# Relation-mean stage: a third PSUM bank for two-tile units, and a later split of the last weight chunk

A Trainium2 kernel in raw Bass, reviewed for correctness before it was run.

## The reference

~~~python
import numpy as np
import jax
import jax.numpy as jnp
def _softmax(x, axis=-1):
    return jax.nn.softmax(x, axis=axis)
def _gelu(x):
    return jax.nn.gelu(x, approximate=True)
def _silu(x):
    return jax.nn.silu(x)
def _sigmoid(x):
    return jax.nn.sigmoid(x)
def _layernorm(x, axis=-1, eps=1e-05):
    m = jnp.mean(x, axis=axis, keepdims=True)
    v = jnp.var(x, axis=axis, keepdims=True)
    return (x - m) / jnp.sqrt(v + eps)
def _scatter_add(tgt, idx, src, axis=0):
    return tgt.at[idx].add(src)
def _segment_sum(src, seg, n):
    return jax.ops.segment_sum(src, seg, n)
kernel_name = 'mk_gnn_preln_d4_gnn_r16_659530'
def setup_inputs(seed: int=0):
    np.random.seed(seed)
    _w = jnp.asarray
    def _rec_inputs():
        import jax
        import jax.numpy as jnp
        _gk = jax.random.key(seed)
        x = -0.0001126 + 1 * jax.random.normal(jax.random.fold_in(_gk, 1), (625, 768), jnp.float32)
        _s = jax.random.randint(jax.random.fold_in(_gk, 2), (5000,), 0, 625, jnp.int32)
        _d = jax.random.randint(jax.random.fold_in(_gk, 3), (5000,), 0, 625, jnp.int32)
        _loop = jnp.arange(625, dtype=jnp.int32)
        src = jnp.concatenate([_s, _d, _loop])
        dst = jnp.concatenate([_d, _s, _loop])
        _o = jnp.argsort(dst, stable=True)
        src = src[_o]
        dst = dst[_o]
        edge_type_3 = jax.random.randint(jax.random.fold_in(_gk, 12), (10625,), 0, 3, jnp.int32)
        edge_type_34 = jax.random.randint(jax.random.fold_in(_gk, 13), (10625,), 0, 34, jnp.int32)
        node_type_3 = jax.random.randint(jax.random.fold_in(_gk, 14), (625,), 0, 3, jnp.int32)
        return (x, src, dst, edge_type_3, edge_type_34, node_type_3)
    x, src, dst, edge_type_3, edge_type_34, node_type_3 = _rec_inputs()
    def _L0_gnn_setup():
        import jax, jax.numpy as jnp
        import numpy as np
        N_NODES = 625
        N_EDGES = 6250
        N_REL = 34
        DIM = 768
        def _graph_encoder(x, edge_index, edge_type, W_rel, W_root, b_rgcn, W_gcn, b_gcn):
            n = x.shape[0]
            src, dst = (edge_index[0], edge_index[1])
            ones = jnp.ones((src.shape[0],), dtype=x.dtype)
            seg = edge_type * n + dst
            agg = jax.ops.segment_sum(x[src], seg, num_segments=N_REL * n)
            cnt = jax.ops.segment_sum(ones, seg, num_segments=N_REL * n)
            mean = agg.reshape(N_REL, n, -1) / jnp.maximum(cnt, 1.0).reshape(N_REL, n, 1)
            h1 = jnp.einsum('rni,rio->no', mean, W_rel) + x @ W_root + b_rgcn
            xw = h1 @ W_gcn
            deg = jax.ops.segment_sum(ones, dst, num_segments=n) + 1.0
            dinv = jax.lax.rsqrt(deg)
            norm = dinv[src] * dinv[dst]
            out = jax.ops.segment_sum(xw[src] * norm[:, None], dst, num_segments=n)
            out = out + xw * (dinv * dinv)[:, None]
            return out + b_gcn
        key = jax.random.key(seed)
        ks = jax.random.split(key, 6)
        scale = 1.0 / np.sqrt(DIM)
        x = jax.random.normal(ks[0], (N_NODES, DIM), dtype=jnp.float32)
        edge_index = jax.random.randint(ks[1], (2, N_EDGES), 0, N_NODES, dtype=jnp.int32)
        edge_type = jax.random.randint(ks[2], (N_EDGES,), 0, N_REL, dtype=jnp.int32)
        W_rel = jax.random.normal(ks[3], (N_REL, DIM, DIM), dtype=jnp.float32) * scale
        W_root = jax.random.normal(ks[4], (DIM, DIM), dtype=jnp.float32) * scale
        b_rgcn = jnp.zeros((DIM,), dtype=jnp.float32)
        W_gcn = jax.random.normal(ks[5], (DIM, DIM), dtype=jnp.float32) * scale
        b_gcn = jnp.zeros((DIM,), dtype=jnp.float32)
        return {'x': x, 'edge_index': edge_index, 'edge_type': edge_type, 'W_rel': W_rel, 'W_root': W_root, 'b_rgcn': b_rgcn, 'W_gcn': W_gcn, 'b_gcn': b_gcn}
    _L0_gnn_all = _L0_gnn_setup()
    _L0_gnn_in = {k: v for k, v in _L0_gnn_all.items() if k in ('W_rel', 'W_root', 'b_rgcn', 'W_gcn', 'b_gcn')}
    del _L0_gnn_all
    def _L1_gnn_setup():
        import jax, jax.numpy as jnp
        import numpy as np
        N_NODES = 625
        D = 768
        N_EDGES = 10000
        def gcn_conv(x, W, b, src, dst, n_nodes):
            h = x @ W
            deg = jax.ops.segment_sum(jnp.ones_like(dst, dtype=h.dtype), dst, num_segments=n_nodes)
            dinv = jnp.where(deg > 0, jax.lax.rsqrt(deg), 0.0)
            norm = dinv[src] * dinv[dst]
            msgs = h[src] * norm[:, None]
            out = jax.ops.segment_sum(msgs, dst, num_segments=n_nodes)
            return out + b
        def add_self_loops(edge_index, n_nodes):
            loop = jnp.arange(n_nodes, dtype=edge_index.dtype)
            src = jnp.concatenate([edge_index[0], loop])
            dst = jnp.concatenate([edge_index[1], loop])
            return (src, dst)
        key = jax.random.key(seed)
        k1, k2, k3, k4 = jax.random.split(key, 4)
        x = jax.random.normal(k1, (N_NODES, D), dtype=jnp.float32)
        edge_index = jax.random.randint(k2, (2, N_EDGES), 0, N_NODES, dtype=jnp.int32)
        glorot = float(np.sqrt(6.0 / (D + D)))
        W1 = jax.random.uniform(k3, (D, D), jnp.float32, -glorot, glorot)
        W2 = jax.random.uniform(k4, (D, D), jnp.float32, -glorot, glorot)
        b1 = jnp.zeros((D,), jnp.float32)
        b2 = jnp.zeros((D,), jnp.float32)
        return {'x': x, 'W1': W1, 'b1': b1, 'W2': W2, 'b2': b2, 'edge_index': edge_index}
    _L1_gnn_all = _L1_gnn_setup()
    _L1_gnn_in = {k: v for k, v in _L1_gnn_all.items() if k in ('W1', 'b1', 'W2', 'b2')}
    del _L1_gnn_all
    def _L2_gnn_setup():
        import jax, jax.numpy as jnp
        import numpy as np
        NUM_NODES = 625
        NUM_EDGES = 10000
        IN_CH = 768
        TYPE_DIM = 128
        HID = 768
        OUT = 768
        NUM_REL = 3
        NUM_NODE_TYPE = 3
        def _glorot(key, shape):
            fan_in, fan_out = (shape[-2], shape[-1])
            lim = (6.0 / (fan_in + fan_out)) ** 0.5
            return jax.random.uniform(key, shape, jnp.float32, -lim, lim)
        def rgcn_conv(h, src, dst, edge_type, w_rel, w_root, bias):
            num_nodes = h.shape[0]
            xw = jnp.einsum('nd,rde->rne', h, w_rel)
            msg = xw[edge_type, src]
            onehot = jax.nn.one_hot(edge_type, NUM_REL, dtype=h.dtype)
            count = jax.ops.segment_sum(onehot, dst, num_segments=num_nodes)
            inv = jnp.where(count > 0, 1.0 / jnp.maximum(count, 1.0), 0.0)
            msg = msg * inv[dst, edge_type][:, None]
            agg = jax.ops.segment_sum(msg, dst, num_segments=num_nodes)
            return agg + h @ w_root + bias
        key = jax.random.key(seed)
        ks = jax.random.split(key, 16)
        d1 = IN_CH + TYPE_DIM
        inp = {'x': jax.random.normal(ks[0], (NUM_NODES, IN_CH), jnp.float32), 'node_type': jax.random.randint(ks[1], (NUM_NODES,), 0, NUM_NODE_TYPE, jnp.int32), 'edge_index': jax.random.randint(ks[2], (2, NUM_EDGES), 0, NUM_NODES, jnp.int32), 'edge_type': jax.random.randint(ks[3], (NUM_EDGES,), 0, NUM_REL, jnp.int32), 'node_emb': jax.random.normal(ks[4], (NUM_NODE_TYPE, TYPE_DIM), jnp.float32), 'w_rel1': _glorot(ks[5], (NUM_REL, d1, d1)), 'w_root1': _glorot(ks[6], (d1, d1)), 'b1': jnp.zeros((d1,), jnp.float32), 'w_rel2': _glorot(ks[7], (NUM_REL, d1, HID)), 'w_root2': _glorot(ks[8], (d1, HID)), 'b2': jnp.zeros((HID,), jnp.float32), 'w_rel3': _glorot(ks[9], (NUM_REL, HID, OUT)), 'w_root3': _glorot(ks[10], (HID, OUT)), 'b3': jnp.zeros((OUT,), jnp.float32)}
        return inp
    _L2_gnn_all = _L2_gnn_setup()
    _L2_gnn_in = {k: v for k, v in _L2_gnn_all.items() if k in ('node_emb', 'w_rel1', 'w_root1', 'b1', 'w_rel2', 'w_root2', 'b2', 'w_rel3', 'w_root3', 'b3')}
    del _L2_gnn_all
    def _L3_gnn_setup():
        import jax, jax.numpy as jnp
        import numpy as np
        N_NODES = 625
        N_EDGES = 6250
        DIM = 768
        key = jax.random.key(seed)
        k1, k2, k3, k4 = jax.random.split(key, 4)
        x = jax.random.normal(k1, (N_NODES, DIM), dtype=jnp.float32)
        edge_index = jax.random.randint(k2, (2, N_EDGES), 0, N_NODES, dtype=jnp.int32)
        W = jax.random.normal(k3, (DIM, DIM), dtype=jnp.float32) / np.sqrt(DIM)
        b = jnp.zeros((DIM,), dtype=jnp.float32)
        return {'x': x, 'edge_index': edge_index, 'W': W, 'b': b}
    _L3_gnn_all = _L3_gnn_setup()
    _L3_gnn_in = {k: v for k, v in _L3_gnn_all.items() if k in ('W', 'b')}
    del _L3_gnn_all
    return {'x': x, 'src': src, 'dst': dst, 'edge_type_3': edge_type_3, 'edge_type_34': edge_type_34, 'node_type_3': node_type_3, 'L0_gnn_W_rel': _L0_gnn_in['W_rel'], 'L0_gnn_W_root': _L0_gnn_in['W_root'], 'L0_gnn_b_rgcn': _L0_gnn_in['b_rgcn'], 'L0_gnn_W_gcn': _L0_gnn_in['W_gcn'], 'L0_gnn_b_gcn': _L0_gnn_in['b_gcn'], 'L1_gnn_W1': _L1_gnn_in['W1'], 'L1_gnn_b1': _L1_gnn_in['b1'], 'L1_gnn_W2': _L1_gnn_in['W2'], 'L1_gnn_b2': _L1_gnn_in['b2'], 'L2_gnn_node_emb': _L2_gnn_in['node_emb'], 'L2_gnn_w_rel1': _L2_gnn_in['w_rel1'], 'L2_gnn_w_root1': _L2_gnn_in['w_root1'], 'L2_gnn_b1': _L2_gnn_in['b1'], 'L2_gnn_w_rel2': _L2_gnn_in['w_rel2'], 'L2_gnn_w_root2': _L2_gnn_in['w_root2'], 'L2_gnn_b2': _L2_gnn_in['b2'], 'L2_gnn_w_rel3': _L2_gnn_in['w_rel3'], 'L2_gnn_w_root3': _L2_gnn_in['w_root3'], 'L2_gnn_b3': _L2_gnn_in['b3'], 'L3_gnn_W': _L3_gnn_in['W'], 'L3_gnn_b': _L3_gnn_in['b']}
def reference(x, src, dst, edge_type_3, edge_type_34, node_type_3, L0_gnn_W_rel, L0_gnn_W_root, L0_gnn_b_rgcn, L0_gnn_W_gcn, L0_gnn_b_gcn, L1_gnn_W1, L1_gnn_b1, L1_gnn_W2, L1_gnn_b2, L2_gnn_node_emb, L2_gnn_w_rel1, L2_gnn_w_root1, L2_gnn_b1, L2_gnn_w_rel2, L2_gnn_w_root2, L2_gnn_b2, L2_gnn_w_rel3, L2_gnn_w_root3, L2_gnn_b3, L3_gnn_W, L3_gnn_b):
    import jax
    import jax.numpy as jnp
    def _L0_gnn_ref(x, edge_index, edge_type, W_rel, W_root, b_rgcn, W_gcn, b_gcn):
        import jax, jax.numpy as jnp
        import numpy as np
        N_NODES = 625
        N_EDGES = 6250
        N_REL = 34
        DIM = 768
        def _graph_encoder(x, edge_index, edge_type, W_rel, W_root, b_rgcn, W_gcn, b_gcn):
            n = x.shape[0]
            src, dst = (edge_index[0], edge_index[1])
            ones = jnp.ones((src.shape[0],), dtype=x.dtype)
            seg = edge_type * n + dst
            agg = jax.ops.segment_sum(x[src], seg, num_segments=N_REL * n)
            cnt = jax.ops.segment_sum(ones, seg, num_segments=N_REL * n)
            mean = agg.reshape(N_REL, n, -1) / jnp.maximum(cnt, 1.0).reshape(N_REL, n, 1)
            h1 = jnp.einsum('rni,rio->no', mean, W_rel) + x @ W_root + b_rgcn
            xw = h1 @ W_gcn
            deg = jax.ops.segment_sum(ones, dst, num_segments=n) + 1.0
            dinv = jax.lax.rsqrt(deg)
            norm = dinv[src] * dinv[dst]
            out = jax.ops.segment_sum(xw[src] * norm[:, None], dst, num_segments=n)
            out = out + xw * (dinv * dinv)[:, None]
            return out + b_gcn
        return _graph_encoder(x, edge_index, edge_type, W_rel, W_root, b_rgcn, W_gcn, b_gcn)
    def _L1_gnn_ref(x, W1, b1, W2, b2, edge_index):
        import jax, jax.numpy as jnp
        import numpy as np
        N_NODES = 625
        D = 768
        N_EDGES = 10000
        def gcn_conv(x, W, b, src, dst, n_nodes):
            h = x @ W
            deg = jax.ops.segment_sum(jnp.ones_like(dst, dtype=h.dtype), dst, num_segments=n_nodes)
            dinv = jnp.where(deg > 0, jax.lax.rsqrt(deg), 0.0)
            norm = dinv[src] * dinv[dst]
            msgs = h[src] * norm[:, None]
            out = jax.ops.segment_sum(msgs, dst, num_segments=n_nodes)
            return out + b
        def add_self_loops(edge_index, n_nodes):
            loop = jnp.arange(n_nodes, dtype=edge_index.dtype)
            src = jnp.concatenate([edge_index[0], loop])
            dst = jnp.concatenate([edge_index[1], loop])
            return (src, dst)
        n = x.shape[0]
        src, dst = add_self_loops(edge_index, n)
        h = gcn_conv(x, W1, b1, src, dst, n)
        h = jax.nn.relu(h)
        out = gcn_conv(h, W2, b2, src, dst, n)
        return out
    def _L2_gnn_ref(x, node_type, edge_index, edge_type, node_emb, w_rel1, w_root1, b1, w_rel2, w_root2, b2, w_rel3, w_root3, b3):
        import jax, jax.numpy as jnp
        import numpy as np
        NUM_NODES = 625
        NUM_EDGES = 10000
        IN_CH = 768
        TYPE_DIM = 128
        HID = 768
        OUT = 768
        NUM_REL = 3
        NUM_NODE_TYPE = 3
        def _glorot(key, shape):
            fan_in, fan_out = (shape[-2], shape[-1])
            lim = (6.0 / (fan_in + fan_out)) ** 0.5
            return jax.random.uniform(key, shape, jnp.float32, -lim, lim)
        def rgcn_conv(h, src, dst, edge_type, w_rel, w_root, bias):
            num_nodes = h.shape[0]
            xw = jnp.einsum('nd,rde->rne', h, w_rel)
            msg = xw[edge_type, src]
            onehot = jax.nn.one_hot(edge_type, NUM_REL, dtype=h.dtype)
            count = jax.ops.segment_sum(onehot, dst, num_segments=num_nodes)
            inv = jnp.where(count > 0, 1.0 / jnp.maximum(count, 1.0), 0.0)
            msg = msg * inv[dst, edge_type][:, None]
            agg = jax.ops.segment_sum(msg, dst, num_segments=num_nodes)
            return agg + h @ w_root + bias
        src, dst = (edge_index[0], edge_index[1])
        h = jnp.concatenate([x, node_emb[node_type]], axis=-1)
        h = jax.nn.relu(rgcn_conv(h, src, dst, edge_type, w_rel1, w_root1, b1))
        h = jax.nn.relu(rgcn_conv(h, src, dst, edge_type, w_rel2, w_root2, b2))
        h = jax.nn.relu(rgcn_conv(h, src, dst, edge_type, w_rel3, w_root3, b3))
        return h
    def _L3_gnn_ref(x, edge_index, W, b):
        import jax, jax.numpy as jnp
        import numpy as np
        N_NODES = 625
        N_EDGES = 6250
        DIM = 768
        n = x.shape[0]
        loop = jnp.arange(n, dtype=edge_index.dtype)
        src = jnp.concatenate([edge_index[0], loop])
        dst = jnp.concatenate([edge_index[1], loop])
        deg = jax.ops.segment_sum(jnp.ones_like(dst, dtype=x.dtype), dst, num_segments=n)
        deg_inv_sqrt = jnp.where(deg > 0, jax.lax.rsqrt(deg), 0.0)
        norm = deg_inv_sqrt[src] * deg_inv_sqrt[dst]
        h = x @ W
        msg = h[src] * norm[:, None]
        out = jax.ops.segment_sum(msg, dst, num_segments=n)
        return out + b
    edge_index = jnp.stack([src, dst])
    h = jnp.maximum(_layernorm(x, axis=-1), 0.0)
    x = x + _L0_gnn_ref(h, edge_index, edge_type_34, L0_gnn_W_rel, L0_gnn_W_root, L0_gnn_b_rgcn, L0_gnn_W_gcn, L0_gnn_b_gcn)
    h = jnp.maximum(_layernorm(x, axis=-1), 0.0)
    x = x + _L1_gnn_ref(h, L1_gnn_W1, L1_gnn_b1, L1_gnn_W2, L1_gnn_b2, edge_index)
    h = jnp.maximum(_layernorm(x, axis=-1), 0.0)
    x = x + _L2_gnn_ref(h, node_type_3, edge_index, edge_type_3, L2_gnn_node_emb, L2_gnn_w_rel1, L2_gnn_w_root1, L2_gnn_b1, L2_gnn_w_rel2, L2_gnn_w_root2, L2_gnn_b2, L2_gnn_w_rel3, L2_gnn_w_root3, L2_gnn_b3)
    h = jnp.maximum(_layernorm(x, axis=-1), 0.0)
    x = x + _L3_gnn_ref(h, edge_index, L3_gnn_W, L3_gnn_b)
    return x
_drawn_inputs = setup_inputs
def setup_inputs(seed=0):
    import zlib
    import numpy as np
    out = dict(_drawn_inputs(seed))
    spreads = {'L0_gnn_b_rgcn': (0.0, 0.1),
     'L0_gnn_b_gcn': (0.0, 0.1),
     'L1_gnn_b1': (0.0, 0.1),
     'L1_gnn_b2': (0.0, 0.1),
     'L2_gnn_b1': (0.0, 0.1),
     'L2_gnn_b2': (0.0, 0.1),
     'L2_gnn_b3': (0.0, 0.1),
     'L3_gnn_b': (0.0, 0.1)}
    factors = {}
    for name, (base, spread) in spreads.items():
        noise = np.random.default_rng([zlib.crc32(name.encode()), seed]).standard_normal(out[name].shape)
        drawn = base * np.exp(spread * noise) if base else spread * noise
        out[name] = jnp.asarray(drawn.astype(out[name].dtype))
    for name, factor in factors.items():
        out[name] = (out[name] * factor).astype(out[name].dtype)
    return out
~~~

## The kernel before

This version passed the check below.

Parts that the change does not touch are left out, as marked.

~~~python
from contextlib import ExitStack
import concourse.bass as bass
from concourse import mybir
ALU = mybir.AluOpType
ACT = mybir.ActivationFunctionType
AX_X = mybir.AxisListType.X
F32 = mybir.dt.float32
F32R = mybir.dt.float32r
F16 = mybir.dt.float16
I32 = mybir.dt.int32
U16 = mybir.dt.uint16
N = 625
NT = 5
NP = N // NT
NPC = NP + 1
NC = NT * NPC
PART = (3 * NPC, 2 * NPC)
BANK = 512
LEFT = BANK - PART[0]
E = 10625
EP = 125
EC = E // EP
SLOT = 128
EPS = 1e-5
# ... lines 25 to 28 left out
def semaphores(nc, tag, ctx):
# ... lines 30 to 34 left out
    def sem(name):
        made.append(nc.alloc_semaphore(f"{tag}_{name}"))
        return made[-1]
    return sem
def sort_edges(nc, tag, src, dst, etype, keys, lot, slot_src, slot_dst, counts, lots=None, tile_of=None):
# ... lines 40 to 43 left out
    with ExitStack() as ctx:
        def sb(name, shape, dt):
            return ctx.enter_context(nc.sbuf_tensor(f"{tag}_{name}", shape, dt))
# ... lines 47 to 78 left out
        ps_cnt = ctx.enter_context(nc.psum_tensor(f"{tag}_ps_cnt", [EP, 2, BANK], F32))
        ps_slot = ctx.enter_context(nc.psum_tensor(f"{tag}_ps_slot", [SLOT, 2, BANK], F32))
# ... lines 81 to 202 left out
def build_adjacency(nc, tag, keys, lot, types, slot_src, slot_dst, counts, adj, adj_all, dinv, ident):
    assert keys % 2 == 0
    with ExitStack() as ctx:
        def sb(name, shape, dt):
            return ctx.enter_context(nc.sbuf_tensor(f"{tag}_{name}", shape, dt))
# ... lines 208 to 218 left out
        ps = ctx.enter_context(nc.psum_tensor(f"{tag}_ps", [NP, 2, 2 * BANK], F32))
        ps_deg = ctx.enter_context(nc.psum_tensor(f"{tag}_ps_deg", [NP, NT, 2], F32))
# ... lines 221 to 232 left out
        def lot_number(i):
            return nc.s_assert_within(i, 0, lots - 1, skip_runtime_bounds_check_because="all edges fit slots_of tiles")
        block = ctx.enter_context(nc.Block())
        @block.gpsimd
# ... lines 237 to 242 left out
        def _(dve):
# ... lines 244 to 261 left out
            for t in range(1, types):
                before = cnt[:, 0:NT, :] if t == 1 else adj_all[:]
                then(v.tensor_tensor(adj_all[:], before, cnt[:, t * NT:(t + 1) * NT, :], ALU.add))
            for k in range(NT):
# ... lines 266 to 275 left out
        def _(pe):
# ... lines 277 to 279 left out
            with pe.Fori(0, keys // 2) as pair:
                for b in range(2):
# ... lines 282 to 287 left out
                    with pe.Fori(first, first + number) as n:
                        i = lot_number(n)
                        pe.wait_ge(onehots_ready, i + 1)
                        for j in range(lot):
                            for h in range(2):
                                cols = slice(0, PART[0]) if h == 0 else slice(PART[0], NC)
                                at = LEFT if h == 0 else BANK
                                mm = t.matmul(ps[:, b, at:at + PART[h]], is_src[:, i % ring, j, :],
                                              is_dst[:, i % ring, j, cols], start=False, stop=False, skip_group_check=True)
# ... lines 297 to 301 left out
            for d in range(NT):
                for k in range(NT):
                    last = t.matmul(ps_deg[:, d, :], total[:, k, column(d):column(d) + NP], ones[:],
                                    start=(k == 0 and d == 0), stop=(k == NT - 1 and d == NT - 1),
                                    skip_group_check=True)
            last.then_inc(degrees_ready, 1)
# ... lines 308 to 328 left out
def normalise(nc, tag, x, h, extra=None):
    width = x.shape[2]
    with ExitStack() as ctx:
        def sb(name, shape, dt):
            return ctx.enter_context(nc.sbuf_tensor(f"{tag}_{name}", shape, dt))
# ... lines 334 to 351 left out
        if extra is not None:
            @block.sync
            def _(sp):
                with nc.allow_non_contiguous_dma(reason="five node types per partition"):
                    sp.dma_start(type_i[:], types.rearrange("(k p) -> p k", p=NP)).then_inc(loaded, 16)
                sp.dma_start(emb_rows[:], emb.unsqueeze(0).broadcast_to([NP, rows, dim])).then_inc(loaded, 16)
# ... lines 358 to 362 left out
        def _(dve):
# ... lines 364 to 385 left out
            if extra is not None:
                dve.wait_ge(loaded, 32)
                then(v.tensor_copy(type_f[:], type_i[:]))
                for t in range(rows):
                    then(v.tensor_scalar(is_type[:], type_f[:], float(t), None, ALU.is_equal))
                    for k in range(NT):
                        out = h[:, k, width:width + dim]
                        if t == 0:
                            last = v.tensor_scalar(out, emb_rows[:, t, :], is_type[:, k:k + 1], None, ALU.mult)
                        else:
                            last = v.scalar_tensor_tensor(out, emb_rows[:, t, :], is_type[:, k:k + 1], out,
                                                          ALU.mult, ALU.add)
                    then(last)
def layer(nc, tag, h, width, out_width, bias, w_rel, relations, adj=None, w_root=None, adj_all=None, dinv=None,
# ... lines 400 to 405 left out
    with ExitStack() as ctx:
        def sb(name, shape, dt):
            return ctx.enter_context(nc.sbuf_tensor(f"{tag}_{name}", shape, dt))
        sem = semaphores(nc, tag, ctx)
        h_hi = sb("h_hi", [NP, NT, width], F32R)
        h_lo = sb("h_lo", [NP, NT, width], F32R)
        a_raw = sb("a_raw", [NP, NT, NC], U16) if mean else None
        a = sb("a", [NP, NT, NC], F32R) if relations else None
        ones = sb("ones", [NP, 128], F32R) if mean else None
        ones_f = sb("ones_f", [NP, 128], F32) if mean else None
        inv = sb("inv", [128, NC], F32) if mean else None
        scaled = sb("scaled", [128, 2, NC], F32) if mean else None
        g_hi = sb("g_hi", [128, fc, NC], F32R)
        g_lo = sb("g_lo", [128, fc, NC], F32R)
# ... lines 420 to 423 left out
        ps_g = ctx.enter_context(nc.psum_tensor(f"{tag}_ps_g", [128, 2, 2 * BANK], F32))
        ps_o = ctx.enter_context(nc.psum_tensor(f"{tag}_ps_o", [128, 2, 2, BANK], F32))
# ... lines 426 to 443 left out
        root = w_root is not None
        per = fc + 1 if mean else fc
        def sums_before(r):
            return (fc if root else 0) + r * per
        def step_of(r):
            return r + root
        def all_nodes(cols):
            return cols.rearrange("p (k c) -> p k c", c=NPC)[:, :, 0:NP]
        block = ctx.enter_context(nc.Block())
        @block.sync
        def _(sp):
            def load_w(w, s):
                for f in range(fc):
                    if f >= ring:
                        sp.wait_ge(w_ready, s * fc + f - ring + 1)
                    elif not (isinstance(s, int) and s == 0):
                        sp.wait_ge(w_ready, s * fc - (fc - 1 - last_in(f)))
                    sp.dma_start(w_raw[:, f % ring, :], w(f)).then_inc(w_loaded[f % ring], 16)
            def last_in(place):
                return max(f for f in range(fc) if f % ring == place)
            sp.dma_start(bias_rows[:], bias.unsqueeze(0).broadcast_to([NP, out_width])).then_inc(bias_loaded, 16)
            if root:
                load_w(lambda f: w_root[f * 128:(f + 1) * 128, :], 0)
            if mean:
                with sp.Fori(0, relations) as r:
                    sp.wait_ge(a_ready, r + 1)
                    sp.dma_start(a_raw[:], adj[bass.ds(r * NT, NT), :, :].rearrange("k p c -> p k c")).then_inc(a_loaded, 16)
                    load_w(lambda f: w_rel[bass.ds(r, 1), f * 128:(f + 1) * 128, :].rearrange("a f o -> f (a o)"), step_of(r))
            elif relations:
                load_w(lambda f: w_rel[f * 128:(f + 1) * 128, :], 0)
        @block.gpsimd
        def _(pool):
            if mean:
                nc.gpsimd.memset(ones_f[:], 1.0).then_inc(ones_ready, 1)
                pool.wait_ge(ones_ready, 1)
                nc.gpsimd.tensor_copy(ones[:], ones_f[:]).then_inc(ones_ready, 1)
            elif relations:
                nc.gpsimd.tensor_copy(a[:], adj_all[:]).then_inc(a_ready, 1)
        @block.scalar
        def _(act):
# ... lines 484 to 488 left out
            def chunk(s, f, to, source, uses, which, k):
                act.wait_ge(w_loaded[f % ring], 16 * (s * uses + f // ring + 1))
                if f == 0 and not (isinstance(s, int) and s == 0):
                    act.wait_ge(o_summed, s * NT)
                nc.scalar.copy(w_hi[:, f, :], w_raw[:, f % ring, :]).then_inc(w_hi_ready, 1)
                act.wait_ge(which, k)
                nc.scalar.copy(to, source).then_inc(g_hi_ready, 1)
            def uses_of(f):
                return len([g for g in range(fc) if g % ring == f % ring])
            if root:
                for f in range(fc):
                    chunk(0, f, all_nodes(g_hi[:, f, :]), all_nodes(ps_g[:, f % 2, LEFT:LEFT + NC]), uses_of(f),
                          g_summed, f + 1)
            if mean:
                nc.scalar.nop().then_inc(a_ready, 1)
                with act.Fori(0, relations) as r:
# ... lines 505 to 507 left out
                    for f in range(fc):
                        chunk(step_of(r), f, g_hi[:, f, :], scaled[:, f % 2, :], uses_of(f), g_freed, r * per + f + 3)
            elif relations:
                for f in range(fc):
                    chunk(0, f, g_hi[:, f, :], ps_g[:, f % 2, LEFT:LEFT + NC], uses_of(f), g_summed, f + 1)
        @block.vector
        def _(dve):
# ... lines 515 to 531 left out
            def take(s, first):
                for d in range(NT):
                    dve.wait_ge(o_summed, s * NT + d + 1)
                    ps = ps_o[0:NP, d % 2, :, 0:half]
                    to = h[:, d, 0:out_width].rearrange("p (a o) -> p a o", a=2)
                    by = dinv[:, d:d + 1] if dinv is not None else 1.0
                    if first:
                        base = bias_rows[:].rearrange("p (a o) -> p a o", a=2)
                    else:
                        base = to
                    v.scalar_tensor_tensor(to, ps, by, base, ALU.mult, ALU.add).then_inc(o_taken, 1)
            dve.wait_ge(bias_loaded, 16)
            if root:
                for f in range(fc):
                    w_low(0, f)
                    g_low(0, f, ps_g[:, f % 2, LEFT:LEFT + NC], all_nodes)
                take(0, True)
            if mean:
                v.engine_nop().then_inc(g_freed, 1)
                with dve.Fori(0, relations) as r:
                    s = step_of(r)
                    dve.wait_ge(g_summed, sums_before(r) + 1)
                    v.tensor_scalar(inv[:], ps_g[:, 0, LEFT:LEFT + NC], 1.0, None, ALU.max).then_inc(g_freed, 1)
                    dve.wait_ge(g_freed, r * per + 2)
                    v.reciprocal(inv[:], inv[:]).then_inc(inv_ready, 1)
                    dve.wait_ge(inv_ready, r + 1)
                    for f in range(fc + 1):
                        if f < fc:
                            dve.wait_ge(g_summed, sums_before(r) + f + 2)
                            if f >= 2:
                                dve.wait_ge(g_ready, s * fc + f - 1)
                            v.tensor_tensor(scaled[:, f % 2, :], ps_g[:, (f + 1) % 2, LEFT:LEFT + NC], inv[:],
                                            ALU.mult).then_inc(g_freed, 1)
                            w_low(s, f)
                        if f >= 1:
                            dve.wait_ge(g_freed, r * per + f + 2)
                            g_low(s, f - 1, scaled[:, (f - 1) % 2, :])
                    take(s, False)
            elif relations:
                for f in range(fc):
                    w_low(0, f)
                    g_low(0, f, ps_g[:, f % 2, LEFT:LEFT + NC])
                take(0, True)
            dve.wait_ge(o_taken, steps * NT)
# ... lines 576 to 581 left out
        def _(pe):
            t = nc.tensor
            def products(s):
                for d in range(NT):
                    if d >= 2:
                        pe.wait_ge(o_taken, s * NT + d - 1)
                    elif not (isinstance(s, int) and s == 0):
                        pe.wait_ge(o_taken, s * NT)
                    for a_half in range(2):
                        cols = slice(a_half * half, (a_half + 1) * half)
                        for f in range(fc):
                            if d == 0 and a_half == 0:
                                pe.wait_ge(g_ready, s * fc + f + 1)
                                pe.wait_ge(w_ready, s * fc + f + 1)
# ... lines 596 to 601 left out
            def over_edges(r, first):
                for f in range(fc):
                    if mean:
                        pe.wait_ge(g_freed, r * per + f + 1)
                    elif f >= 2:
                        pe.wait_ge(g_ready, f - 1)
                    buf = (first + f) % 2
                    for k in range(NT):
                        for part, rows in enumerate((h_hi, h_lo)):
                            for p in range(2):
                                at, cols = (LEFT, slice(0, PART[0])) if p == 0 else (BANK, slice(PART[0], NC))
                                mm = t.matmul(ps_g[:, buf, at:at + PART[p]], rows[:, k, f * 128:(f + 1) * 128],
                                              a[:, k, cols], start=(k == 0 and part == 0),
                                              stop=(k == NT - 1 and part == 1))
                    mm.then_inc(g_summed, 1)
            if root:
                for f in range(fc):
                    if f >= 2:
                        pe.wait_ge(g_ready, f - 1)
                    for d in range(NT):
                        at = LEFT + column(d)
                        mm = t.transpose(ps_g[:, f % 2, at:at + NP], h[:, d, f * 128:(f + 1) * 128], ident[0:NP, 0:NP])
                    mm.then_inc(g_summed, 1)
                pe.wait_ge(h_ready, NT)
                products(0)
            pe.wait_ge(h_ready, NT)
            if mean:
                pe.wait_ge(ones_ready, 2)
                with pe.Fori(0, relations) as r:
                    pe.wait_ge(a_ready, r + 2)
                    pe.wait_ge(g_freed, r * per + 1)
                    for k in range(NT):
                        for p in range(2):
                            at, cols = (LEFT, slice(0, PART[0])) if p == 0 else (BANK, slice(PART[0], NC))
                            mm = t.matmul(ps_g[:, 0, at:at + PART[p]], ones[:], a[:, k, cols],
                                          start=(k == 0), stop=(k == NT - 1))
                    mm.then_inc(g_summed, 1)
                    over_edges(r, 1)
                    products(step_of(r))
            elif relations:
                pe.wait_ge(a_ready, 1)
                over_edges(0, 0)
                products(0)
UNIT = 3
UNIT_COLS = UNIT * SLOT
TWO = 2 * SLOT
def plan_units(nc, tag, dst, types, tile_of, lots, slot_src, slot_dst, units, src_index, row_index, row_inv, targets,
               plan):
    u_max = units
    with ExitStack() as ctx:
        def sb(name, shape, dt):
            return ctx.enter_context(nc.sbuf_tensor(f"{tag}_{name}", shape, dt))
# ... lines 654 to 671 left out
        rank = sb("rank", [u_max, N], F32)
        third = sb("third", [u_max, 1], F32)
        type_cnt = sb("type_cnt", [u_max, N], F32)
        rank_t = sb("rank_t", [NP, NT, u_max], F32)
# ... lines 676 to 697 left out
        ps_cnt = ctx.enter_context(nc.psum_tensor(f"{tag}_ps_cnt", [u_max, 2, BANK], F32))
        ps_t = ctx.enter_context(nc.psum_tensor(f"{tag}_ps_t", [NP, 2, BANK], F32))
        per_bank = BANK // cols
        ps_row = ctx.enter_context(nc.psum_tensor(f"{tag}_ps_row", [SLOT, 2, BANK], F32))
        ps_x = ctx.enter_context(nc.psum_tensor(f"{tag}_ps_x", [128, 2, 256], F32))
        assert u_max <= 2 * per_bank
        loaded = sem("loaded")
        consts_ready = sem("consts_ready")
# ... lines 706 to 748 left out
        def _(dve):
# ... lines 750 to 782 left out
            then(v.tensor_tensor_scan(rank[:], present[:], zeros[:].broadcast_to([u_max, N]), 0.0, ALU.add, ALU.add))
            then(v.tensor_scalar(third[:], rank[:, N - 1:N], float(TWO), None, ALU.is_gt))
            then(v.tensor_scalar(rank[:], rank[:], -1.0 - (4 * SLOT - 1), None, ALU.add))
            then(v.tensor_tensor(rank[:], rank[:], present[:], ALU.mult))
# ... lines 787 to 816 left out
            dve.wait_ge(rows_done, 1)
            for bank in range(2):
                u0, u1 = bank * per_bank, min(u_max, (bank + 1) * per_bank)
                ps = ps_row[:, bank, 0:(u1 - u0) * cols].rearrange("p (u a t) -> p u a t", a=3, t=UNIT)
                v.tensor_scalar(row_dst[:, u0:u1, :], ps[:, :, 0, :], -1.0, None, ALU.add)
                v.tensor_scalar(row_f[:, u0:u1, :], ps[:, :, 1, :], float(SLOT), None, ALU.mult)
# ... lines 823 to 837 left out
        def _(pe):
# ... lines 839 to 854 left out
            for k in range(NT):
                for i, a in enumerate((rank, type_cnt)):
                    t.transpose(ps_t[:, i, k * u_max:(k + 1) * u_max], a[:, k * NP:(k + 1) * NP], ident[0:u_max, 0:u_max])
            t.transpose(ps_x[0:1, 1, 0:u_max], third[:], ident[0:u_max, 0:u_max]).then_inc(turned, 1)
            for k in range(NT):
                pe.wait_ge(rows_ready, k + 1)
                for u in range(u_max):
                    at = u % per_bank * cols
                    mm = t.matmul(ps_row[:, u // per_bank, at:at + cols], is_slot[:, :, u],
                                  load[:, u].rearrange("p a t -> p (a t)"), start=(k == 0 and u % per_bank == 0),
                                  stop=(k == NT - 1 and u in (per_bank - 1, u_max - 1)), skip_group_check=True)
                mm.then_inc(rows_used, 1)
            pe.wait_ge(rows_used, NT)
# ... lines 868 to 872 left out
def add_means(nc, tag, units, w_rel, rows, sums, plan, src_index, slot_dst, row_index, row_inv, targets):
# ... lines 874 to 876 left out
    with ExitStack() as ctx:
        def sb(name, shape, dt):
            return ctx.enter_context(nc.sbuf_tensor(f"{tag}_{name}", shape, dt))
# ... lines 880 to 893 left out
        ps_g = ctx.enter_context(nc.psum_tensor(f"{tag}_ps_g", [128, 2, BANK], F32))
        ps_y = ctx.enter_context(nc.psum_tensor(f"{tag}_ps_y", [SLOT, UNIT, 2, BANK], F32))
        list_loaded = sem("list_loaded")
        w_loaded = [sem(f"w_loaded{f}") for f in range(fc)]
        index_ready = sem("index_ready")
        gathered = [sem(f"gathered{j}") for j in range(UNIT)]
        scattered = [sem(f"scattered{j}") for j in range(UNIT)]
        picked = sem("picked")
        e_hi_ready = sem("e_hi_ready")
        e_ready = sem("e_ready")
        w_hi_ready = sem("w_hi_ready")
        w_ready = sem("w_ready")
        w_used = sem("w_used")
        g_summed = sem("g_summed")
        g_hi_ready = sem("g_hi_ready")
        g_ready = sem("g_ready")
        y_ready = sem("y_ready")
        y_free = sem("y_free")
        waited = sem("waited")
        def count(eng):
            return eng.value_load(plan[0:1, 3, 0:1], min_val=1, max_val=units - 1)
        def unit(u):
            return nc.s_assert_within(u, 0, units - 2, skip_runtime_bounds_check_because="units - 1 bounds their number")
        def has_third(eng, u):
            return eng.value_load(plan[0:1, 1, bass.ds(u, 1)], min_val=0, max_val=1)
        def if_third(eng, third, body):
            with eng.If(third):
                body(3)
            with eng.Else():
                body(2)
        def per_bank(tiles):
            return BANK // (tiles * SLOT)
        def sums_in_bank(i, tiles):
            per = per_bank(tiles)
            return ps_g[:, i % 2, 0:per * tiles * SLOT].rearrange("p (c s) -> p c s", c=per)
        assert fc % 2 == 0
        block = ctx.enter_context(nc.Block())
        @block.sync
        def _(sp):
            def load(u, first):
                kind = sp.value_load(plan[0:1, 0, bass.ds(u, 1)], min_val=0, max_val=w_rel.shape[0] - 1)
                if not first:
                    sp.wait_ge(picked, u)
                sp.dma_start(list_now[:], targets[bass.ds(u, 1), :].broadcast_to([SLOT, UNIT_COLS])).then_inc(list_loaded, 16)
                for f in range(fc):
                    if not first:
                        sp.wait_ge(w_ready, fc * u - fc + f + 1)
                    sp.dma_start(w_raw[:, f, :], w_rel[bass.ds(kind, 1), f * 128:(f + 1) * 128, :].rearrange("a f o -> f (a o)"))\
                        .then_inc(w_loaded[f], 16)
            load(0, True)
            with sp.Fori(1, count(sp) + 1) as u:
                load(nc.s_assert_within(u, 1, units - 1, skip_runtime_bounds_check_because="as above"), False)
        @block.gpsimd
        def _(pool):
            def wait(semaphore, value):
                pool.wait_ge(semaphore, value)
                pool.sem_inc(waited, 1)
            def gather(u, n):
                nc.gpsimd.tensor_copy(src_now[:], src_index[:, bass.ds(UNIT * u, UNIT)]).then_inc(index_ready, 1)
                wait(index_ready, n)
                for j in range(UNIT):
                    nc.gpsimd.indirect_dma_start(out=e_raw[:, j, :], out_offset=None, in_=rows,
                                                 in_offset=bass.IndirectOffsetOnAxis(ap=src_now[:, j:j + 1], axis=0))\
                        .then_inc(gathered[j], 16)
            def scatter(u, n, third):
                nc.gpsimd.tensor_copy(row_now[:], row_index[:, bass.ds(UNIT * u, UNIT)]).then_inc(index_ready, 1)
                wait(index_ready, n)
                wait(y_ready, 2 * u + 4)
                def add(tiles):
                    for j in range(tiles):
                        nc.gpsimd.indirect_dma_start(out=sums, in_=y[:, j, :], in_offset=None, compute_op=ALU.add,
                                                     out_offset=bass.IndirectOffsetOnAxis(ap=row_now[:, j:j + 1], axis=0))\
                            .then_inc(scattered[j], 16)
                if_third(pool, third, add)
            def added(u, third, thirds):
                for j in range(2):
                    pool.wait_ge(scattered[j], 16 * u + 16)
                pool.sem_inc(waited, 1)
                with pool.If(third):
                    pool.wait_ge(scattered[2], 16 * thirds)
                    pool.sem_inc(waited, 1)
            def thirds_to(u):
                return pool.value_load(plan[0:1, 2, bass.ds(u, 1)], min_val=0, max_val=units)
            nc.gpsimd.nop().then_inc(y_free, 1)
            gather(0, 1)
            third = has_third(pool, 0)
            pool.wait_ge(e_ready, UNIT)
            gather(1, 2)
            scatter(0, 3, third)
            with pool.Fori(1, count(pool)) as n:
                u = nc.s_assert_within(n, 1, units - 2, skip_runtime_bounds_check_because="units - 1 bounds their number")
                third, third_before, thirds_before = has_third(pool, u), has_third(pool, u - 1), thirds_to(u - 1)
                wait(e_ready, UNIT * u + UNIT)
                gather(u + 1, 2 * u + 2)
                added(u - 1, third_before, thirds_before)
                nc.gpsimd.nop().then_inc(y_free, 1)
                scatter(u, 2 * u + 3, third)
            end = count(pool)
            last = nc.s_assert_within(end - 1, 0, units - 2, skip_runtime_bounds_check_because="units - 1 bounds their number")
            third, thirds = has_third(pool, last), thirds_to(last)
            added(last, third, thirds)
        @block.scalar
        def _(act):
            nc.scalar.preload_act_table(ACT.Copy)
            def split_e(u, j):
                act.wait_ge(gathered[j], 16 * u + 16)
                nc.scalar.copy(e_hi[:, j, :], e_raw[:, j, :]).then_inc(e_hi_ready, 1)
            def split_w(u, f):
                act.wait_ge(w_loaded[f], 16 * u + 16)
                nc.scalar.copy(w_hi[:, f, :], w_raw[:, f, :]).then_inc(w_hi_ready, 1)
            for j in range(UNIT):
                split_e(0, j)
            for f in range(fc):
                split_w(0, f)
            nc.scalar.nop().then_inc(y_ready, 2)
            with act.Fori(0, count(act)) as n:
                u = unit(n)
                third = has_third(act, u)
                def split_g(tiles):
                    per = per_bank(tiles)
                    for f in range(0, fc, per):
                        act.wait_ge(g_summed, fc * u + f + per)
                        nc.scalar.copy(g_hi[:, f:f + per, 0:tiles * SLOT], sums_in_bank(f // per, tiles)).then_inc(g_hi_ready, per)
                if_third(act, third, split_g)
                for f in range(fc):
                    act.wait_ge(w_used, fc * u + f + 1)
                    if f == fc - 1:
                        act.wait_ge(y_free, u + 1)
                        nc.scalar.activation(y[:, 1, :].rearrange("p (a o) -> p a o", a=2), ps_y[:, 1, :, 0:half], ACT.Copy,
                                             scale=row_inv[:, bass.ds(UNIT * u + 1, 1)]).then_inc(y_ready, 1)
                    split_w(u + 1, f)
                    if 0 < f <= UNIT:
                        split_e(u + 1, f - 1)
        @block.vector
        def _(dve):
            v = nc.vector
            def make_pick(u):
                dve.wait_ge(list_loaded, 16 * u + 16)
                for j in range(UNIT):
                    ins = v.tensor_scalar(pick[:, j, :], list_now[:], slot_dst[:, bass.ds(UNIT * u + j, 1)], None,
                                          ALU.is_equal)
                ins.then_inc(picked, 1)
            def split_e(u, j):
                dve.wait_ge(e_hi_ready, UNIT * u + j + 1)
                v.tensor_tensor(e_lo[:, j, :], e_raw[:, j, :], e_hi[:, j, :].bitcast(F32), ALU.subtract)\
                    .then_inc(e_ready, 1)
            def split_w(u, f):
                dve.wait_ge(w_hi_ready, fc * u + f + 1)
                v.tensor_tensor(w_lo[:, f, :], w_raw[:, f, :], w_hi[:, f, :].bitcast(F32), ALU.subtract)\
                    .then_inc(w_ready, 1)
            v.engine_nop().then_inc(g_ready, 2)
            make_pick(0)
            for j in range(UNIT):
                split_e(0, j)
            for f in range(fc):
                split_w(0, f)
            with dve.Fori(0, count(dve)) as n:
                u = unit(n)
                third = has_third(dve, u)
                def split_g(tiles):
                    per = per_bank(tiles)
                    for f in range(0, fc, per):
                        dve.wait_ge(g_hi_ready, fc * u + f + per)
                        at = slice(0, tiles * SLOT)
                        v.tensor_tensor(g_lo[:, f:f + per, at], sums_in_bank(f // per, tiles),
                                        g_hi[:, f:f + per, at].bitcast(F32), ALU.subtract).then_inc(g_ready, per)
                def take_y(tiles):
                    dve.wait_ge(w_used, fc * u + fc)
                    dve.wait_ge(y_free, u + 1)
                    for j in range(0, tiles, 2):
                        ins = v.tensor_scalar(y[:, j, :].rearrange("p (a o) -> p a o", a=2), ps_y[:, j, :, 0:half],
                                              row_inv[:, bass.ds(UNIT * u + j, 1)], None, ALU.mult)
                    ins.then_inc(y_ready, 1)
                if_third(dve, third, split_g)
                make_pick(u + 1)
                for f in range(fc):
                    if f == fc - 1:
                        if_third(dve, third, take_y)
                    split_w(u + 1, f)
                    if 0 < f <= UNIT:
                        split_e(u + 1, f - 1)
        @block.tensor
        def _(pe):
            t = nc.tensor
            with pe.Fori(0, count(pe)) as n:
                u = unit(n)
                third = has_third(pe, u)
                def sums_and_products(tiles):
                    cols = tiles * SLOT
                    pe.wait_ge(picked, u + 1)
                    pe.wait_ge(e_ready, UNIT * u + UNIT)
                    per = per_bank(tiles)
                    for f in range(fc):
                        if f % per == 0:
                            pe.wait_ge(g_ready, fc * u + max(f - per, 0) + 2)
                        sums = sums_in_bank(f // per, tiles)[:, f % per, :]
                        for j in range(UNIT):
                            for part, e in enumerate((e_hi, e_lo)):
                                mm = t.matmul(sums, e[:, j, f * 128:(f + 1) * 128], pick[:, j, 0:cols],
                                              start=(j == 0 and part == 0), stop=(j == UNIT - 1 and part == 1))
                        if f % per == per - 1:
                            mm.then_inc(g_summed, per)
                    pe.wait_ge(y_ready, 2 * u + 2)
                    for f in range(fc):
                        pe.wait_ge(g_ready, fc * u + f + 3)
                        pe.wait_ge(w_ready, fc * u + f + 1)
                        for j in range(tiles):
                            at = slice(j * SLOT, (j + 1) * SLOT)
                            for g, w in ((g_hi, w_hi), (g_hi, w_lo), (g_lo, w_hi)):
                                for o in range(2):
                                    mm = t.matmul(ps_y[:, j, o, 0:half], g[:, f, at], w[:, f, o * half:(o + 1) * half],
                                                  start=(f == 0 and g is g_hi and w is w_hi),
                                                  stop=(f == fc - 1 and g is g_lo))
                        mm.then_inc(w_used, 1)
                if_third(pe, third, sums_and_products)
def store_rows(nc, tag, rows, to, zero_from=None):
    width = rows.shape[2]
    with ExitStack() as ctx:
        sem = semaphores(nc, tag, ctx)
        zeros = ctx.enter_context(nc.sbuf_tensor(f"{tag}_zeros", [SLOT, width], F32))
        cleared = sem("cleared")
        stored = sem("stored")
        block = ctx.enter_context(nc.Block())
        @block.vector
        def _(dve):
            nc.vector.memset(zeros[:], 0.0).then_inc(cleared, 1)
        @block.sync
# ... lines 1121 to 1136 left out
def setup(nc, x_dram, x, ident):
    with ExitStack() as ctx:
        x_loaded = ctx.enter_context(nc.semaphore("x_loaded"))
        ident_cleared = ctx.enter_context(nc.semaphore("ident_cleared"))
# ... lines 1141 to 1151 left out
def gnn_kernel(nc, d, out):
# ... lines 1153 to 1159 left out
    adj2 = nc.dram_tensor("adj2", (keys2, NP, NC), U16, kind="Internal").ap()
    targets = nc.dram_tensor("targets", (units, UNIT_COLS), F32, kind="Internal").ap()
    rows0 = nc.dram_tensor("rows0", (N, dim), F32, kind="Internal").ap()
    sums0 = nc.dram_tensor("sums0", (N + SLOT, dim), F32, kind="Internal").ap()
    with ExitStack() as ctx:
        x = ctx.enter_context(nc.sbuf_tensor("x_rows", [NP, NT, dim], F32))
        h = ctx.enter_context(nc.sbuf_tensor("h_rows", [NP, NT, wide], F32))
        ident = ctx.enter_context(nc.sbuf_tensor("ident", [128, 128], F32))
        adj_all = ctx.enter_context(nc.sbuf_tensor("adj_all", [NP, NT, NC], U16))
        dinv = ctx.enter_context(nc.sbuf_tensor("dinv", [NP, NT], F32))
        setup(nc, d["x"], x, ident)
        with ExitStack() as part:
            def sb(name, shape, dt):
                return part.enter_context(nc.sbuf_tensor(name, shape, dt))
# ... lines 1174 to 1184 left out
        with ExitStack() as part:
            def sb(name, shape, dt):
                return part.enter_context(nc.sbuf_tensor(name, shape, dt))
# ... lines 1188 to 1193 left out
            with ExitStack() as early:
                counts = early.enter_context(nc.sbuf_tensor("s0_counts", [1, 2, types0], I32))
                lots = early.enter_context(nc.sbuf_tensor("s0_lots", [EP, types0], F32))
                tile_of = early.enter_context(nc.sbuf_tensor("s0_tile_of", [EP, EC], F32))
# ... lines 1198 to 1209 left out
        for i, (a, b) in enumerate(((wide, wide), (wide, dim), (dim, dim)), 1):
            layer(nc, f"l2{i}", h, a, b, d[f"L2_gnn_b{i}"], d[f"L2_gnn_w_rel{i}"], types2, adj=adj2,
                  w_root=d[f"L2_gnn_w_root{i}"], ident=ident, relu=True, x=x if i == 3 else None)
        normalise(nc, "n3", x, h)
        gcn("l3", "L3_gnn_W", "L3_gnn_b", x=x)
        stored = ctx.enter_context(nc.semaphore("out_stored"))
# ... lines 1216 to 1220 left out
_INS = ["x", "src", "dst", "edge_type_3", "edge_type_34", "node_type_3", "L0_gnn_W_rel", "L0_gnn_W_root",
# ... lines 1222 to 1224 left out
def kernel(**inputs):
# ... lines 1226 to 1231 left out
    for name in _INS:
        a = _np.ascontiguousarray(inputs[name])
        arrays[f"in_{name}"] = a
        aps[name] = nc.dram_tensor(f"in_{name}", a.shape, _mybir.dt.from_np(a.dtype), kind="ExternalInput").ap()
    out = nc.dram_tensor("out_0", arrays["in_x"].shape, F32, kind="ExternalOutput").ap()
    gnn_kernel(nc, aps, out)
    r = _run(nc, [arrays], core_ids=[0])
    return r.results[0]["out_0"]
~~~

## The change

In `add_means`, a unit with two tiles leaves the third tile's bank of `ps_y` idle. The change puts the third pair of sums there, so the tensor engine can form all six sums without waiting for a `ps_g` bank to be emptied. It also moves the hi/lo split of the last weight chunk from the tail of the previous unit into the current unit's `split_g`, after the first sums are copied. This shortens the scalar and vector work between the last product and the next unit's sums.

~~~diff
--- before.py
+++ after.py
@@ -924,10 +924,13 @@
         def per_bank(tiles):
             return BANK // (tiles * SLOT)
         def sums_in_bank(i, tiles):
             per = per_bank(tiles)
-            return ps_g[:, i % 2, 0:per * tiles * SLOT].rearrange("p (c s) -> p c s", c=per)
-        assert fc % 2 == 0
+            bank = ps_y[:, 2, 0, :] if is_spare(i, tiles) else ps_g[:, i % 2, :]
+            return bank[:, 0:per * tiles * SLOT].rearrange("p (c s) -> p c s", c=per)
+        def is_spare(i, tiles):
+            return tiles == 2 and i == 2
+        assert fc % 2 == 0 and fc <= 3 * per_bank(2)
         block = ctx.enter_context(nc.Block())
         @block.sync
         def _(sp):
             def load(u, first):
@@ -1002,9 +1005,9 @@
                 act.wait_ge(w_loaded[f], 16 * u + 16)
                 nc.scalar.copy(w_hi[:, f, :], w_raw[:, f, :]).then_inc(w_hi_ready, 1)
             for j in range(UNIT):
                 split_e(0, j)
-            for f in range(fc):
+            for f in range(fc - 1):
                 split_w(0, f)
             nc.scalar.nop().then_inc(y_ready, 2)
             with act.Fori(0, count(act)) as n:
                 u = unit(n)
@@ -1013,16 +1016,19 @@
                     per = per_bank(tiles)
                     for f in range(0, fc, per):
                         act.wait_ge(g_summed, fc * u + f + per)
                         nc.scalar.copy(g_hi[:, f:f + per, 0:tiles * SLOT], sums_in_bank(f // per, tiles)).then_inc(g_hi_ready, per)
+                        if f == 0:
+                            split_w(u, fc - 1)
                 if_third(act, third, split_g)
                 for f in range(fc):
                     act.wait_ge(w_used, fc * u + f + 1)
                     if f == fc - 1:
                         act.wait_ge(y_free, u + 1)
                         nc.scalar.activation(y[:, 1, :].rearrange("p (a o) -> p a o", a=2), ps_y[:, 1, :, 0:half], ACT.Copy,
                                              scale=row_inv[:, bass.ds(UNIT * u + 1, 1)]).then_inc(y_ready, 1)
-                    split_w(u + 1, f)
+                    else:
+                        split_w(u + 1, f)
                     if 0 < f <= UNIT:
                         split_e(u + 1, f - 1)
         @block.vector
         def _(dve):
@@ -1044,9 +1050,9 @@
             v.engine_nop().then_inc(g_ready, 2)
             make_pick(0)
             for j in range(UNIT):
                 split_e(0, j)
-            for f in range(fc):
+            for f in range(fc - 1):
                 split_w(0, f)
             with dve.Fori(0, count(dve)) as n:
                 u = unit(n)
                 third = has_third(dve, u)
@@ -1056,8 +1062,10 @@
                         dve.wait_ge(g_hi_ready, fc * u + f + per)
                         at = slice(0, tiles * SLOT)
                         v.tensor_tensor(g_lo[:, f:f + per, at], sums_in_bank(f // per, tiles),
                                         g_hi[:, f:f + per, at].bitcast(F32), ALU.subtract).then_inc(g_ready, per)
+                        if f == 0:
+                            split_w(u, fc - 1)
                 def take_y(tiles):
                     dve.wait_ge(w_used, fc * u + fc)
                     dve.wait_ge(y_free, u + 1)
                     for j in range(0, tiles, 2):
@@ -1065,14 +1073,13 @@
                                               row_inv[:, bass.ds(UNIT * u + j, 1)], None, ALU.mult)
                     ins.then_inc(y_ready, 1)
                 if_third(dve, third, split_g)
                 make_pick(u + 1)
-                for f in range(fc):
-                    if f == fc - 1:
-                        if_third(dve, third, take_y)
+                for f in range(fc - 1):
                     split_w(u + 1, f)
                     if 0 < f <= UNIT:
                         split_e(u + 1, f - 1)
+                if_third(dve, third, take_y)
         @block.tensor
         def _(pe):
             t = nc.tensor
             with pe.Fori(0, count(pe)) as n:
@@ -1083,9 +1090,11 @@
                     pe.wait_ge(picked, u + 1)
                     pe.wait_ge(e_ready, UNIT * u + UNIT)
                     per = per_bank(tiles)
                     for f in range(fc):
-                        if f % per == 0:
+                        if f % per == 0 and is_spare(f // per, tiles):
+                            pe.wait_ge(y_ready, 2 * u + 2)
+                        elif f % per == 0:
                             pe.wait_ge(g_ready, fc * u + max(f - per, 0) + 2)
                         sums = sums_in_bank(f // per, tiles)[:, f % per, :]
                         for j in range(UNIT):
                             for part, e in enumerate((e_hi, e_lo)):
~~~

## The check

The check is the build for the chip, then a run in the instruction-level simulator with its race detector on. The run must end, and the outputs must be finite and agree with the reference within bounds. The ways it can end:

A. it passes
B. a data race: two accesses to the same memory (SBUF, PSUM or DRAM) that nothing orders, a PSUM bank conflict among them
C. a semaphore race: a wait that different increments can meet, or an increment or clear that is not ordered with a wait and can change what the wait sees
D. deadlock or hang: instructions wait on each other for ever, whether the build finds the cycle, the simulator stops, or the run times out
E. NaN or inf turns up in an output or on the way
F. wrong values: finite, but they differ from the reference by more than the check allows
G. a read of memory that was never written or still holds another tile's data, or an access out of bounds
H. the build refuses the kernel: no space, an operand or instruction that the hardware rules do not allow, or a check of the builder such as low-precision accumulation
I. the chip stops the program with an error

## The review, before the run

Numbers used: `fc` = 768/128 = 6, `per_bank(2)` = 2, `per_bank(3)` = 1. A two-tile unit has banks i = 0, 1, 2, and the new assert holds (6 <= 6).

**Spare bank, safe.** `ps_y` is [128, 3, 2, 512] F32, so `ps_y[:, 2, 0, :]` is one whole bank.
- A three-tile unit u-1 reads it in `take_y`. PE now waits `y_ready >= 2u + 2` before f = 4. That count is 2 from the start plus one scalar and one vector increment per finished unit.
- Neither engine can add its unit-u increment first, because that needs `w_used` from products behind the same threshold.
- A two-tile unit u-1 reads it in `split_g`. PE's f = 0 wait, `g_ready >= 6u + 2`, covers both readers.
- Two-tile products write only j = 0 and 1, so they share no bank with the readers of the spare.
- Later three-tile products begin with `start=True`, so old sums do not leak in.

**`g_ready`, `g_summed`, `g_hi_ready`, safe.** Step sizes are unchanged. Product f waits for 6u+f+3, met at +4, +6, +8 for two tiles and one by one for three.

**Deadlock, none found.** `y_ready` of unit u-1 needs `y_free >= u`, which the pool gives after `gather(u)` and `added(u-2)`. It does not depend on unit u's sums. Vector keeps `take_y` after `split_w(u+1, 4)`, where it effectively was.

**Order of weight splits, safe inside the loop.** Chunks go 0..4 of unit 0, 5 of unit 0, 0..4 of unit 1, and so on, so `w_hi_ready >= fc * u + f + 1` still names the right chunk. Scalar overwrites `w_hi[:, 5, :]` only after waiting `w_used >= 6(u-1) + 6` in the previous trip. Vector's write of `w_lo` follows through `w_hi_ready`. Both `If` branches emit the split once.

**Last trip, least trust.** Let C be the count. SP runs `sp.Fori(1, count(sp) + 1)`, so it loads units 0..C, one more than is computed.
- Previously, trip C-1 ran `split_w(C, f)` for all six chunks, so every load was waited for, the surplus one included.
- Now that trip splits only chunks 0..4 of unit C. Chunk 5 of unit C would be split in trip C, which does not exist.
- SP still issues its load. The guard `w_ready >= 6C - 6 + 5 + 1 = 6C` is met by `split_w(C-1, 5)` in the last trip.
- `w_loaded[5]` therefore receives C+1 increments of 16, and the largest wait is 16(C-1)+16 = 16C. Nothing observes the last increment or the last write to `w_raw[:, 5, :]`.

The other surplus work is still consumed. The list is taken by `make_pick(C)`, the gathers by `split_e(C, j)`, and the scatters by `added(last, ...)`.

The Trainium skill's DMA page ("DMA: Bandwidth & Descriptors") says the completion semaphore is the ordering an author has. An engine barrier at the end of the block does not show that this transfer landed.

After the block, the semaphores from `semaphores(nc, tag, ctx)` are released. The helper's body is not shown, but repeated per-phase counts from zero imply clearing and reuse. The DMA's increment is then unordered with that clear, and with waits of whoever gets the semaphore next. The SBUF under `w_raw` is also reused by later phases, so there is a data race behind it. The clear at stage exit comes before any later buffer access, so the semaphore fault should be reported first. In simulated time the load probably lands early, so values may look right, but a detector that follows ordering should still object.

**Numerics, shapes, uninitialised reads, safe.** The arithmetic is the same. Slicing the bank view then rearranging gives the same [128, c, s] view. The spare is written before it is read.

Chances: A 20, B 29, C 43, D 3, E 1, F 1, G 1, H 1, I 1.

Forecast: C

## The result

The version failed with a semaphore race.

~~~text
SemaphoreRace: Pool (I-3940) clears semaphore 108:l0_means_w_loaded5 from 560 to 0 but is not ordered after these increments of it, which may then land after it:
  SP (I-2920) (incremented it to 560)
~~~

## The repair

A later version passed the same check. Against the failing version:

~~~diff
--- before.py
+++ after.py
@@ -938,20 +938,22 @@
                 if not first:
                     sp.wait_ge(picked, u)
                 sp.dma_start(list_now[:], targets[bass.ds(u, 1), :].broadcast_to([SLOT, UNIT_COLS])).then_inc(list_loaded, 16)
                 for f in range(fc):
                     if not first:
                         sp.wait_ge(w_ready, fc * u - fc + f + 1)
                     sp.dma_start(w_raw[:, f, :], w_rel[bass.ds(kind, 1), f * 128:(f + 1) * 128, :].rearrange("a f o -> f (a o)"))\
                         .then_inc(w_loaded[f], 16)
             load(0, True)
-            with sp.Fori(1, count(sp) + 1) as u:
+            end = count(sp)
+            with sp.Fori(1, end + 1) as u:
                 load(nc.s_assert_within(u, 1, units - 1, skip_runtime_bounds_check_because="as above"), False)
+            sp.wait_ge(w_loaded[fc - 1], 16 * end + 16)
         @block.gpsimd
         def _(pool):
             def wait(semaphore, value):
                 pool.wait_ge(semaphore, value)
                 pool.sem_inc(waited, 1)
             def gather(u, n):
                 nc.gpsimd.tensor_copy(src_now[:], src_index[:, bass.ds(UNIT * u, UNIT)]).then_inc(index_ready, 1)
                 wait(index_ready, n)
                 for j in range(UNIT):
~~~

## Why

**The surplus load.** In `add_means`, SP loads weights for one unit more than is computed. `load(0, True)` is followed by `with sp.Fori(1, count(sp) + 1) as u:`, so with count C the units 0..C are loaded. The scalar, vector and tensor engines run `Fori(0, count(...))`, which covers units 0..C-1. Each load ends in `.then_inc(w_loaded[f], 16)`, so every `w_loaded[f]` receives 16(C + 1).

**Before the change** the last compute trip, u = C-1, called `split_w(u + 1, f)` for all six chunks. Scalar's `act.wait_ge(w_loaded[f], 16 * u + 16)` then reached 16C + 16 on every semaphore. The surplus load was waited for and split, although no product used its data.

**After the change** the scalar trip reads `else: split_w(u + 1, f)`, so it splits only chunks 0..4 of the next unit. Chunk 5 moved to `split_w(u, fc - 1)` inside `split_g`. For chunk 5 the largest wait is now at u = C-1, namely 16C. SP's own guard before that load waits on `w_ready`, not on `w_loaded`. No engine waits for the last 16 of `w_loaded[5]`.

**The message.** It names `l0_means_w_loaded5`, which is chunk fc - 1 = 5. Its value 560 is 35 increments of 16, so units 0..34 were loaded and C = 34. The largest wait was 16 * 34 = 544. The increment from 544 to 560 belongs to the load for u = 34. Pool's clear at the end of the stage is not ordered after it, and the tool lists only this increment. Chunks 0..4 are not named: their surplus loads are still met by `split_w(34, f)` in the trip u = 33.

**The repair.** The line that cures it is `sp.wait_ge(w_loaded[fc - 1], 16 * end + 16)`. With `end` = 34 it waits for exactly 560. SP then leaves its program only after the last transfer has raised its full count, so the clear can be ordered after it. This is a cure, not a silencing of the check: the wait is for the completion itself, so the write to `w_raw[:, 5, :]` has landed too.

`end = count(sp)` and `sp.Fori(1, end + 1)` only keep the count for use after the loop. The trips are the same, and the surplus load is still issued.

The repair leaves the spare bank in `ps_y`, the new `y_ready` wait and the moved `take_y` as they were, and that version passed. They had nothing to do with the failure. Not loading chunk 5 for unit C would be another way out; not run.

**Not settled.** The failing run stopped at the clear, so it does not show whether its outputs were right. The clear found the semaphore at 560, so in that run the increment had already landed. The code that clears the semaphore is left out, and so is what next uses `w_raw`'s memory.

## On a chip

It could do harm, but the run shows none: a late transfer could raise the semaphore after its clear, or write into SBUF that a later phase reuses. The Trainium skill's "DMA: Bandwidth & Descriptors" says a DMA's data is known to have landed only once its full completion count has arrived, and nothing waited for that count. By the code the load may be issued early in the last trip, with products and scatters still to come, so it would probably land in time; no chip run is shown.

## The review in hindsight

The review was right in cause and letter. The step that decided it was to count loads against waits past the last trip: "`w_loaded[5]` therefore receives C+1 increments of 16, and the largest wait is 16(C-1)+16 = 16C." The message bears this out: it shows 560, where the largest wait by the code is 544.

It also checked the other prefetched work of unit C and found it consumed, which agrees with the tool naming only `w_loaded5`. The clear at stage exit was an inference from counts that start at zero, since the helper's body is left out; the message confirmed it.

Its 29 for a data race rested on the same unawaited transfer. Its reason for choosing C, that the clear comes before any later access to the buffer, fits the order in which the tool reported. No real flaw shows.

## What to carry to other kernels

When a producer loop runs one trip ahead of its consumers, count increments and the largest wait for each semaphore at the end of the last trip. A split that moves from "next unit" to "this unit" can also remove the wait that absorbed the surplus load, as it did here. A DMA issued by SP, as here, needs a wait that shows its full completion count has arrived before its semaphore is cleared, even if nobody uses the data. Such a wait can stand after the loop on the issuing engine, if the clear and the release are ordered after that engine's wait.
